# A change to a kernel

A Trainium2 kernel in Tile. Each change is traced through the code before it is run; then its result is given, and at the end why.

## The inputs

From the reference program:

~~~python
kernel_name = 'mk_conv_preact_d4_conv_nhwc16_321fe6'
~~~

The reference program's inputs, by name, type and shape:

~~~text
x: float32 [1024, 16, 16, 16]
L0_conv_core0: float32 [1, 16, 16, 16]
L0_conv_core1: float32 [16, 16, 16, 16]
L0_conv_core2: float32 [16, 16, 16, 1]
L1_conv_conv1_w: float32 [16, 1, 3, 3]
L1_conv_conv1_b: float32 [16]
L1_conv_conv2_w: float32 [16, 1, 3, 3]
L1_conv_conv2_b: float32 [16]
L1_conv_fc0_w: float32 [128, 48]
L1_conv_fc0_b: float32 [128]
L1_conv_fc1_w: float32 [16, 128]
L1_conv_fc1_b: float32 [16]
L2_conv_filters: float32 [3, 3, 16, 16]
L2_conv_bias: float32 [16]
L3_conv_conv1_w: float32 [16, 1, 3, 3]
L3_conv_conv1_b: float32 [16]
L3_conv_conv2_w: float32 [16, 1, 3, 3]
L3_conv_conv2_b: float32 [16]
L3_conv_fc0_w: float32 [128, 48]
L3_conv_fc0_b: float32 [128]
L3_conv_fc1_w: float32 [16, 128]
L3_conv_fc1_b: float32 [16]
~~~

## The kernel

This version passes the check below. Parts that the changes do not touch are left out, as marked.

~~~python
from collections import defaultdict
from contextlib import ExitStack
import concourse.bass as bass
import concourse.tile as tile
from concourse import mybir
from concourse._compat import with_exitstack
from concourse.masks import make_identity
F32 = mybir.dt.float32
BF16 = mybir.dt.bfloat16
AF = mybir.ActivationFunctionType
ALU = mybir.AluOpType
AX = mybir.AxisListType
ENG = mybir.EngineType
ORDERED = {ENG.PE, ENG.DVE, ENG.Activation, ENG.Pool}
PSUM = bass.MemoryType.PSUM
B, S, C = 1024, 16, 16
P = 128
NB = 512
NCH = B // NB
NL = 32
HID = 128
GN_EPS = 1e-5
ALIVE = 0.1
TERMS = [
# ... lines 25 to 34 left out
XPATS = [(0, 1), (2, None), (None, 0), (1, 2)]
# ... lines 36 to 45 left out
    tiles = defaultdict(lambda: [None, None])
# ... lines 47 to 50 left out
TRIPLES = [
# ... lines 52 to 56 left out
NSLOT = 24
def triple(wo):
    k, w = divmod(3 * wo, S)
    if w >= S - 2:
        n = 2 if w == S - 1 else 3
        return n, 12 + 3 * n
    return w % 2, 6 * k + 3 * (w % 2)
def channel(q, k, g):
    return 12 * q + 3 * ((k - g) % 4) + k
@with_exitstack
def conv_preact_kernel(ctx: ExitStack, tc: tile.TileContext, a: dict, out: bass.AP):
    nc = tc.nc
    V, A, G, T = nc.vector, nc.scalar, nc.gpsimd, nc.tensor
    ctx.enter_context(tc.manual_schedule(engines=ORDERED))
    const = ctx.enter_context(tc.tile_pool(name="const", bufs=1))
    big = ctx.enter_context(tc.tile_pool(name="big", bufs=1))
    dram = ctx.enter_context(tc.tile_pool(name="dram", bufs=1, space=bass.MemoryType.DRAM))
    XN = [big.tile([P, NL, NB], F32, tag=f"xn{i}", name=f"xn{i}") for i in range(2)]
    xf = [
        [dram.tile([8, 4, P, NB], F32, tag=f"xf{l}_{n}", name=f"xf{l}_{n}") for n in range(NCH)]
# ... lines 77 to 79 left out
    def stage(es, sb, ps):
        for key, sizes, kw in (("sb", sb, {}), ("ps", ps, {"space": PSUM})):
            p = es.enter_context(
                tc.tile_pool(name=f"{key}{len(pool)}", bufs=1, reuse_waits="tile", **kw)
            )
            pool[key] = p, sizes
        pool[len(pool)] = None
    def work(shape, tag, name, dt=F32):
        p, sizes = pool["sb"]
        return p.tile(shape, dt, tag=tag, name=name, bufs=sizes[tag])
    def bank(shape, tag, name):
        p, sizes = pool["ps"]
        return p.tile(shape, F32, tag=tag, name=name, bufs=sizes[tag])
    def psum(shape, name):
        return bank(shape, shared[0], name)
    flip, on_vector, shared = [0], [False], ["m"]
    def evac(dst, src):
        flip[0] ^= 1
        if flip[0] and not on_vector[0]:
            A.copy(dst, src)
        else:
            V.tensor_copy(dst, src)
    ident = const.tile([P, P], F32, tag="ident", name="ident")
    make_identity(nc, ident)
    def cst(name, shape, dt=F32):
        return const.tile(shape, dt, tag=name, name=name)
# ... lines 106 to 125 left out
        rows = slice(64 * hf, 64 * hf + 64)
# ... lines 127 to 160 left out
    def nca_weights(pre, room):
        L = {}
        fz = dram.tile([3, S + 2, HID], F32, tag=pre + "fz", name=pre + "fz")
        L["wy"] = wy = dram.tile([3, 4, 2, S, NSLOT, HID], F32, tag=pre + "wy", name=pre + "wy")
        L["pack"] = dram.tile([P, 833], F32, tag=pre + "pk", name=pre + "pk")
        flat = room.rearrange("p n b -> p (n b)")
        def tmp(rows, line, lo, n):
            return flat[0:rows, NB * line + lo : NB * line + lo + n]
        fc0n, fc1n = tmp(HID, 0, 0, 48), tmp(16, 0, 64, HID)
# ... lines 170 to 198 left out
        def dense0():
            pt = psum([16, 3, HID], pre + "pt")
            for s in range(3):
                T.transpose(pt[:, s], fc0n[:, 16 * s : 16 * s + 16], ident)
            evac(fc0t, pt.rearrange("p s k -> p (s k)"))
            nc.sync.dma_start(
                fz[:, 1 : S + 1].rearrange("s h k -> h s k"), fc0t.rearrange("p (s k) -> p s k", s=3)
            )
            nc.sync.dma_start(fz[:, 0], zero[0:3])
            nc.sync.dma_start(fz[:, S + 1], zero[0:3])
        def bias_lines():
            pf = psum([48, 3 * HID], pre + "pf")
            T.matmul(pf, ones, fc0t, start=True, stop=True)
            V.tensor_scalar(fcb, pf, cb, None, ALU.mult)
        def bias_rows():
            pb = psum([HID, 256], pre + "pb")
            for s in range(3):
                T.matmul(
                    pb, fcb[:, HID * s : HID * s + HID], ind[:, s], start=s == 0, stop=s == 2
                )
            V.tensor_scalar(pk[:, 512:768], pb, b0, None, ALU.add)
        def dense1():
            pt = psum([P, 16], pre + "pt1")
            T.transpose(pt, fc1n, ident[0:16, 0:16])
            V.memset(pk[:, 768:832], 0.0)
            for par in range(2):
                evac(pk[:, 768 + 48 * par : 784 + 48 * par], pt)
        def xpats():
            xw = pk[:, 0:512].rearrange("p (n k) -> p n k", n=4)
            V.memset(xw, 0.0)
            for n, pat in enumerate(XPATS):
                for v, s in enumerate(pat):
                    if s is not None:
                        nc.sync.dma_start(xw[16 * v : 16 * v + 16, n], fz[s, 1 : S + 1])
            for g in range(1, 4):
                nc.sync.dma_start(xw[32 * g : 32 * g + 32], xw[0:32])
            nc.sync.dma_start(L["pack"], pk)
# ... lines 236 to 252 left out
        def order():
# ... lines 254 to 263 left out
            for n, pats in enumerate(TRIPLES):
                for i, pat in enumerate(pats):
                    for v in range(2):
                        if pat[v] is None:
                            for s in slots(n, i):
                                nc.sync.dma_start(
                                    wy.rearrange("q g v h s k -> v s (q g) h k")[v, s],
                                    zero[0:12].unsqueeze(1).broadcast_to([12, S, HID]),
                                )
        def slots(n, i):
            return [6 * k + 3 * n + i for k in range(3)] if n < 2 else [12 + 3 * n + i]
        def fold(n):
            def go():
                for f in range(2):
                    uses = []
                    for m, pats in enumerate(TRIPLES):
                        for i, pat in enumerate(pats):
                            over = m == 2 and i > 0 or m == 3 and i > 1
                            if over == bool(f):
                                for v in range(2):
                                    if pat[v] == n:
                                        ks = range(3) if m < 2 else [m - 2]
                                        uses += zip(ks, slots(m, i), [v] * 3)
                    if not uses:
                        continue
                    e = fold_e[f]
                    for a2 in range(2):
                        pe = psum([P, NB], pre + "pe")
                        for hh in range(2):
                            h0 = NB * (2 * hh + a2)
                            T.matmul(
                                pe[64 * hh : 64 * hh + 36], tp[:, n, f], fs[:, h0 : h0 + NB],
                                start=True, stop=True,
                            )
                        for hh in range(2):
                            rows = slice(64 * hh, 64 * hh + 36)
                            evac(e[rows, NB * a2 : NB * a2 + NB], pe[rows])
                    for k, s, v in uses:
                        for hh in range(2):
                            r0 = 64 * hh + 12 * k
                            nc.sync.dma_start(
                                wy.rearrange("q g v h s k -> v s (q g) h k")[
                                    v, s, :, 8 * hh : 8 * hh + 8
                                ],
                                e[r0 : r0 + 12].rearrange("p (h k) -> p h k", h=8),
                            )
            return go
        steps = [inputs, 8, dense0, 4, bias_lines, 4, bias_rows, dense1, xpats, taps, 8, order, 4]
        return L, steps + [x for n in range(len(TERMS)) for x in (fold(n), 10)]
    conv = {}
    def conv_weights(room):
        fw = cst("fw", [P, 3, 4, C, 2])
        hw = cst("hw", [P, 3, C, 2])
        b2 = conv["b2"] = cst("b2", [P, 1])
        fn = room[:, 0:384].rearrange("p (y w o) -> p y w o", y=3, w=8)
        hn = cst("hn", [P, 3, C])
        V.memset(room[:, 0:384], 0.0)
        V.memset(hn, 0.0)
        V.memset(hw, 0.0)
        f = a["L2_conv_filters"]
        with nc.allow_non_contiguous_dma(reason="weights"):
            for w in range(8):
                for kw in range(3):
                    if 0 <= w + kw - 1 < 8:
                        wi = w + kw - 1
                        nc.sync.dma_start(
                            fn[32 * (wi // 2) + wi % 2 : 32 * (wi // 2) + 32 : 2, :, w],
                            f[:, kw].rearrange("y i o -> i y o"),
                        )
            nc.sync.dma_start(hn[0:32:2], f[:, 2].rearrange("y i o -> i y o"))
            nc.sync.dma_start(hn[97:128:2], f[:, 0].rearrange("y i o -> i y o"))
            for m in range(4):
                for v in range(2):
                    nc.sync.dma_start(
                        b2[32 * m + v : 32 * m + 32 : 2], a["L2_conv_bias"].unsqueeze(1)
                    )
        def spread():
            for y in range(3):
                V.tensor_copy(fw[:, y], fn[:, y].rearrange("p (w v) o -> p w o v", v=2))
            V.tensor_copy(hw[0:32, :, :, 1], hn[0:32])
            V.tensor_copy(hw[96:128, :, :, 0], hn[96:128])
        conv["fw"] = fw.rearrange("p y w o v -> p y (w o v)")
        conv["hw"] = hw.rearrange("p y o v -> p y (o v)")
        conv["spread"] = spread
    g_dram = dram.tile([S, 16, S, 256], F32, tag="g_dram", name="g_dram")
    w_dram = dram.tile([NL, 2, P, 16 * P], F32, tag="w_dram", name="w_dram")
    c_dram = dram.tile([16, 256], F32, tag="c_dram", name="c_dram")
    def train_setup(room):
        flat = room.rearrange("p n b -> p (n b)")
        c0 = flat[0:16, 14336:14592].rearrange("p (i o) -> p i o", o=S)
        c0n = flat[:, 0:32].rearrange("p (t k) -> p t k", t=2)
        c2 = flat[0:16, 512:768]
        c1n = flat[:, 1024:1536].rearrange("p (t f) -> p t f", t=2)
        nc.sync.dma_start(
            c1n,
            a["L0_conv_core1"].rearrange("k o i q -> (k o) (i q)").rearrange("(t p) f -> p t f", p=P),
        )
        nc.sync.dma_start(c2, a["L0_conv_core2"].rearrange("r o i k -> r (o i k)"))
        nc.sync.dma_start(
            c0n, a["L0_conv_core0"].rearrange("r o i k -> (r o i) k").rearrange("(t p) k -> p t k", p=P)
        )
        c1t = flat[0:16, 2048:6144].rearrange("p (t i m) -> p t i m", t=2, i=S)
        for t in range(2):
            for i2 in range(0, S, 4):
                pt = psum([16, 4, P], "pc1")
                for j in range(4):
                    T.transpose(pt[:, j], c1n[:, t, 16 * (i2 + j) : 16 * (i2 + j) + 16], ident)
                evac(c1t[:, t, i2 : i2 + 4], pt)
        for t in range(2):
            g = flat[:, 6144 + 4096 * t : 10240 + 4096 * t].rearrange("p (o j i) -> p o j i", o=S, j=S)
            for i2 in range(0, S, 2):
                pg = psum([P, 2, S, S], "pg")
                for j in range(2):
                    T.matmul(pg[:, j], c1t[:, t, i2 + j], c2, start=True, stop=True)
                evac(g[:, :, i2 : i2 + 2, :].rearrange("p o j i -> p j o i"), pg)
            nc.sync.dma_start(
                g_dram[:, 8 * t : 8 * t + 8].rearrange("o k q f -> (k q) o f"),
                g.rearrange("p o j i -> p o (j i)"),
            )
        pt = psum([16, 2, P], "pc0")
        for t in range(2):
            T.transpose(pt[:, t], c0n[:, t], ident)
        for t in range(2):
            evac(
                c0[:, :, 8 * t : 8 * t + 8].rearrange("p i o -> p o i"),
                pt[:, t].rearrange("p (o i) -> p o i", i=S),
            )
        nc.sync.dma_start(c_dram, c0.rearrange("p i o -> p (i o)"))
    def line_sum(parts, name, own):
        st = {}
        def first():
            if own:
                st["t"] = parts[0]()
                return add(parts[1])()
            st["t"] = work([P, 2, NB], "t4", name)
            V.tensor_tensor(st["t"], parts[0](), parts[1](), ALU.add)
        def add(p):
            return lambda: V.tensor_tensor(st["t"], st["t"], p(), ALU.add)
        def last():
            st["s"] = work([P, NB], "s", name + "s")
            V.tensor_tensor(st["s"], st["t"][:, 0], st["t"][:, 1], ALU.add)
        return st, [(1.2, first)] + [(1.2, add(p)) for p in parts[2:]] + [(0.8, last)]
    def squares(X, l0, n, on_act):
        def piece(l):
            def go():
                q = work([P, 2, NB], "t4", "sq")
                if on_act:
                    A.activation(q, X[:, l : l + 2], AF.Square)
                else:
                    V.tensor_tensor(q, X[:, l : l + 2], X[:, l : l + 2], ALU.mult)
                return q
            return go
        return [piece(l) for l in range(l0, l0 + n, 2)]
    def each(X, l0, n, m, op):
        def piece(l):
            def go():
                part = X[:, l : l + 2]
                V.tensor_tensor(part, part, m().unsqueeze(1).broadcast_to([P, 2, NB]), op)
            return (1.2, go)
        return [piece(l) for l in range(l0, l0 + n, 2)]
    def held(st):
        def copy():
            st["m"] = work([P, NB], "s", "m")
            A.copy(st["m"], st["p"])
        return [1, copy, 1]
    def rstd(st):
        def root():
            st["t"] = work([P, NB], "s", "t")
            A.activation(st["t"], st["ve"], AF.Sqrt)
        def newton():
            ve, t = st["ve"], st["t"]
            r = st["r"] = work([P, NB], "n", "r")
            V.reciprocal(r, t)
            V.tensor_tensor(t, r, r, ALU.mult)
            V.tensor_tensor(t, t, ve, ALU.mult)
            V.tensor_scalar(t, t, -0.5, 1.5, ALU.mult, ALU.add)
            V.tensor_tensor(r, r, t, ALU.mult)
        return [2, root, 3, (6, newton)]
    def norm_lines(X, gm, on_act=True):
        parts = [lambda l=l: X[:, l : l + 2] for l in range(0, NL, 2)]
        s1, steps = line_sum(parts, "s1", False)
        s2, more = line_sum(squares(X, 0, NL, on_act), "s2", True)
        st = {}
        def mean():
            st["p"] = psum([P, NB], "pmean")
            T.matmul(st["p"], gm, s1["s"], start=True, stop=True)
        def var():
            st["v"] = psum([P, NB], "pvar")
            T.matmul(st["v"], gm, s2["s"], start=True, stop=True)
        def keep():
            st["ve"] = work([P, NB], "n", "ve")
            V.tensor_scalar(st["ve"], st["v"], GN_EPS, None, ALU.add)
        steps = steps + [2, mean] + held(st) + each(X, 0, NL, lambda: st["m"], ALU.subtract)
        steps += more + [2, var, 1, keep] + rstd(st)
        return steps + each(X, 0, NL, lambda: st["r"], ALU.mult)
    def norm_cw(X, on_act):
        steps, st = [], {}
        for q in range(4):
            l0 = 8 * q
            parts = [lambda l=l: X[:, l : l + 2] for l in range(l0, l0 + 8, 2)]
            s1, more1 = line_sum(parts, "s1", False)
            s2, more2 = line_sum(squares(X, l0, 8, on_act), "s2", True)
            def mean(q=q, s1=s1):
                st["p"] = psum([P, NB], "pmean")
                T.matmul(st["p"], gm_cw, s1["s"], start=True, stop=True)
            def var(q=q, s2=s2):
                st["v"] = psum([P, NB], "pvar")
                rows = slice(32 * q, 32 * q + 32)
                T.matmul(
                    st["v"][rows], gv_cw.rearrange("p f j -> p (f j)"), s2["s"],
                    start=True, stop=True,
                )
            def keep(q=q):
                if q == 0:
                    st["ve"] = work([P, NB], "n", "ve")
                rows = slice(32 * q, 32 * q + 32)
                V.tensor_scalar(st["ve"][rows], st["v"][rows], GN_EPS, None, ALU.add)
            steps += more1 + [2, mean] + held(st) + each(X, l0, 8, lambda: st["m"], ALU.subtract)
            steps += more2 + [2, var, 1, keep]
        def spread(q):
            def go():
                st["p"] = psum([P, NB], "pr")
                rows = slice(32 * q, 32 * q + 32)
                T.matmul(st["p"], sel[rows], st["r"][rows], start=True, stop=True)
            return go
        steps += rstd(st) + [4]
        for q in range(4):
            steps += [spread(q)] + held(st) + each(X, 8 * q, 8, lambda: st["m"], ALU.mult)
        return steps
    def load_wc(X, src):
        return [
            lambda wh=wh, h=h: nc.sync.dma_start(X[:, 16 * wh + h : 16 * wh + h + 2], rows_wc(src, wh, h, 2))
            for wh in range(2)
            for h in range(0, S, 2)
        ]
    def load_cw(X, src):
        return [
            lambda q=q, w=w: nc.sync.dma_start(
                X[:, 8 * q + w : 8 * q + w + 2], src[w : w + 2, q].rearrange("w p b -> p w b")
            )
            for q in range(4)
            for w in range(0, 8, 2)
        ]
    def tile_cw(t, i):
        return t[i % 8, i // 8]
    def rows_wc(t, wh, h, n=1):
        t = t[4 * wh : 4 * wh + 4].rearrange("w q (c h) b -> (w q c) h b", h=S)
        return t[:, h : h + n]
    def rows_in(t, w):
        return t[w // 2].rearrange("q (c v h) b -> v (q c) h b", v=2, h=S)[w % 2]
    def input_steps(X, n):
        steps = []
        def load(h, xs):
            for bg in range(4):
                b0 = n * NB + bg * P
                x = work([P, 4, S, C], "xi", "xin")
                nc.sync.dma_start(
                    x.rearrange("p h w c -> p (h w c)"),
                    a["x"][b0 : b0 + P, h : h + 4].rearrange("b h w c -> b (h w c)"),
                )
                xs.append(x)
        def turn(h, j, wh, xs):
            pt = psum([P, 4, P], "ptin")
            for bg in range(4):
                T.transpose(
                    pt[:, bg], xs[bg][:, j, 8 * wh : 8 * wh + 8].rearrange("p w c -> p (w c)"), ident
                )
            evac(X[:, 16 * wh + h + j], pt.rearrange("p g b -> p (g b)"))
        for h in range(0, S, 4):
            xs = []
            steps += [lambda h=h, xs=xs: load(h, xs), 8]
            for j in range(4):
                for wh in range(2):
                    steps.append(lambda h=h, j=j, wh=wh, xs=xs: turn(h, j, wh, xs))
        for w in range(S):
            steps.append(
                lambda w=w: nc.sync.dma_start(
                    rows_in(xf[0][n], w),
                    X[16 * (w % 8) : 16 * (w % 8) + 16, 16 * (w // 8) : 16 * (w // 8) + 16],
                )
            )
        return steps
    def output_steps(n):
        steps = []
        def load(h, st):
            st["x"] = work([P, 2, NB], "xs", "xs")
            st["o"] = work([P, 4, 2, P], "xo", "xo")
            for w in range(S):
                nc.sync.dma_start(
                    st["x"][16 * (w % 8) : 16 * (w % 8) + 16, w // 8], rows_in(xf[4][n], w)[:, h]
                )
        def turn(bg, st):
            pt = psum([P, 2, P], "ptout")
            for wh in range(2):
                T.transpose(pt[:, wh], st["x"][:, wh, bg * P : bg * P + P], ident)
            evac(st["o"][:, bg], pt)
        def store(h, st):
            nc.sync.dma_start(
                out[n * NB : n * NB + NB, h].rearrange("(g b) w c -> b g (w c)", g=4),
                st["o"].rearrange("p g w c -> p g (w c)"),
            )
# ... lines 565 to 573 left out
    def layer_train(X, n):
        st = {}
        def gload(i):
            q, w2 = divmod(i, 8)
            g = st["g", i // 2] = work([P, 4, 256], "gq", "gq")
            for r in range(4):
                nc.sync.dma_start(
                    g[32 * r : 32 * r + 16], g_dram[4 * q + r, :, 2 * w2 : 2 * w2 + 4]
                )
        def wload(i, ih):
            w = st["w", i, ih] = work([P, S, 4, 2, S], "w", "w")
            if n > 0:
                nc.sync.dma_start(w.rearrange("p i c v o -> p (i c v o)"), w_dram[i, ih])
        def build(i, ih):
# ... lines 588 to 600 left out
            nc.sync.dma_start(w_dram[i, ih], w.rearrange("p i c v o -> p (i c v o)"))
        def fetch(i):
            st["r", i] = work([P, NB], "r", "res0")
            nc.sync.dma_start(st["r", i], tile_cw(xf[0][n], i))
        def prepare(i, k):
            if i >= NL:
                return
            if n > 0:
                if k in (0, 4):
                    wload(i, k // 4)
                return
            if k == 0 and i % 2 == 1 and i + 1 < NL:
                gload(i + 1)
            if k in (0, 4):
                build(i, k // 4)
        def start():
            if n == 0:
                st["c0"] = work([P, 256], "c0", "c0")
                for r in range(4):
                    nc.sync.dma_start(st["c0"][32 * r : 32 * r + 16], c_dram)
                gload(0)
            for k in range(8):
                prepare(0, k)
            fetch(0)
        def piece(i, k):
            def go():
                if k == 0:
                    st["po"] = bank([P, NB], "o", "po0")
                po = st["po"]
                for j in range(4 * k, 4 * k + 4):
                    ih, i1 = divmod(j, S)
                    T.matmul(
                        po, st["w", i, ih][:, i1].rearrange("p c v o -> p (c v o)"),
                        X[:, 16 * ih + i1], start=j == 0, stop=j == NL - 1,
                    )
                prepare(i + 1, k)
                if k == 0 and i + 1 < NL:
                    fetch(i + 1)
                if k == 7:
                    r = st["r", i]
                    V.tensor_tensor(r, r, po, ALU.add)
                    nc.sync.dma_start(tile_cw(xf[1][n], i), r)
            return go
        return start, [piece(i, k) for i in range(NL) for k in range(8)]
    def layer_conv(X, n):
        st = {}
        def start():
            fetch(0)
        def fetch(h):
            for wh in range(2):
                r = st["r", wh, h] = work([P, NB], "r", "res2")
                nc.sync.dma_start(r.unsqueeze(1), rows_wc(xf[2][n], wh, h))
        def pieces(h):
            ys = [y for y in range(3) if 0 <= h + y - 1 < S]
            def inner(y):
                for wh in range(2):
                    T.matmul(
                        st["po", h][wh], conv["fw"][:, y], X[:, 16 * wh + h + y - 1],
                        start=y == ys[0], stop=y == ys[-1],
                    )
            def first():
                if h + 1 < S:
                    fetch(h + 1)
                st["po", h] = [bank([P, NB], "o", "po2") for _ in range(2)]
                inner(ys[0])
            def across():
                for y in ys[1:-1]:
                    inner(y)
                for y in ys:
                    for wh in range(2):
                        rows, cols = (slice(0, 32), slice(96, 128))[:: 1 - 2 * wh]
                        T.matmul(
                            st["po", h][wh][cols], conv["hw"][rows, y],
                            X[rows, 16 * (1 - wh) + h + y - 1], start=False, stop=False,
                        )
                if h > 0:
                    finish(h - 1)
            def last():
                inner(ys[-1])
                if h == S - 1:
                    finish(h)
            return [first, across, last]
        def finish(h):
            for wh in range(2):
                r = st["r", wh, h]
                V.scalar_tensor_tensor(r, st["po", h][wh], conv["b2"], r, ALU.add, ALU.add)
                nc.sync.dma_start(rows_wc(xf[3][n], wh, h), r.unsqueeze(1))
        return start, [x for h in range(S) for x in pieces(h)]
    def layer_nca(X, n, l, L, xo=None):
        st = {}
        quads = [(q, w2, v) for q in range(4) for w2 in range(8) for v in range(2)]
        AHEAD, FAR = 2, 3
        BANKS, SKEW = 6, (0, 1, 2, 1)
        def rows_of(q, w2, v):
            return [16 * (4 * q + j) + 2 * w2 + v for j in range(4)]
        def weights(m):
            if m >= len(quads):
                return
            q, w2, v = quads[m]
            slot = triple(2 * w2 + v)[1]
            if q > 0:
                st["wq", m] = work([P, 3, HID], "wq", "wq")
                nc.sync.dma_start(
                    st["wq", m],
                    L["wy"][q - 1].rearrange("g v h s k -> (g v h) s k")[:, slot : slot + 3],
                )
        def lines(m):
            if m >= len(quads) or triple(2 * quads[m][1] + quads[m][2])[0] < 2:
                return
            nx = st["nx", m] = work([P, 2, NB], "nx", "nx")
            for r in rows_of(*quads[m]):
                tiles = row_tiles(r)
                g = tiles[0][0] % 4
                over = [t[0] % C for t in tiles if t[0] % 4 != g]
                c, n1 = over[0], len(over)
                nc.sync.dma_start(
                    nx[32 * g : 32 * g + 32, 0:n1],
                    X[32 * (c % 4) : 32 * (c % 4) + 32, 8 * (c // 4) : 8 * (c // 4) + n1],
                )
        def fetch(i):
            r = st["r", *divmod(i, 8)] = work([P, NB], "r", "res1")
            nc.sync.dma_start(r, tile_cw(xf[l][n], i))
        def start():
            st["m"] = work([P, 8, NB], "mask", "mask", BF16)
            for m in range(AHEAD):
                weights(m)
            for m in range(FAR):
                lines(m)
        def fc1(q, w2, v, hid):
            if v == 0:
                st["po"] = bank([P, NB], "o", "po1")
            po = st["po"]
            for j in range(4):
                T.matmul(
                    po[32 * j : 32 * j + 32], nca["w1"][:, v], hid[j], start=v == 0, stop=v == 1
                )
            if v == 1:
                finish(q, w2, po)
        def finish(q, w2, po):
            if q == 0:
                V.tensor_scalar(
                    st["f", w2][64:96], po[96:128], nca["b1"][96:128], ALIVE, ALU.add, ALU.is_gt
                )
            u = st["u", q, w2] = work([P, NB], "u", "u")
            V.scalar_tensor_tensor(u, po, nca["b1"], X[:, 8 * q + w2], ALU.add, ALU.add)
            if q > 0:
                residual(q, w2)
                return
            def masked():
                for w in range(w2 - 1 if w2 else 0, 8 if w2 == 7 else w2):
                    mask(w)
                    residual(0, w)
            after(2, masked)
        def flags(w2):
            f = st["f", w2] = work([P, NB], "f", "flags", BF16)
            V.tensor_scalar(f[96:128], X[96:128, w2], ALIVE, None, ALU.is_gt)
        def mask(w2):
            m = st["m"][:, w2]
            cnt = []
            for rg in (slice(96, 128), slice(64, 96)):
                pc = bank([P, NB], "h", "pcnt")
                ds = [d for d in range(3) if 0 <= w2 + d - 1 < 8]
                for d in ds:
                    T.matmul(
                        pc, alive_w[rg, d].rearrange("p c v h -> p (c v h)"),
                        st["f", w2 + d - 1][rg], start=d == ds[0], stop=d == ds[-1],
                    )
                cnt.append(pc)
            V.tensor_scalar(m, cnt[0], 0.5, None, ALU.is_gt)
            V.scalar_tensor_tensor(m, cnt[1], 0.5, m, ALU.is_gt, ALU.mult)
        def residual(q, w2):
            u, r = st["u", q, w2], st["r", q, w2]
            G.tensor_tensor(u, u, st["m"][:, w2], ALU.mult)
            G.tensor_tensor(r, r, u, ALU.add)
            if xo is None:
                nc.sync.dma_start(tile_cw(xf[l + 1][n], 8 * q + w2), r)
                return
            after(5, lambda: turn(q, w2, r))
        def turn(q, w2, r):
            pt = psum([P, 4, 4, 2, S], "ptx")
            for bg in range(4):
                T.transpose(
                    pt[:, bg].rearrange("p c v h -> p (c v h)"), r[:, bg * P : bg * P + P], ident
                )
            for v in range(2):
                evac(
                    xo[:, :, :, 2 * w2 + v, 4 * q : 4 * q + 4].rearrange("p g h c -> p g c h"),
                    pt[:, :, :, v],
                )
        later = []
        def after(n, fn):
            later.append((st["slot"] + n, fn))
        def plan():
            todo = [[] for _ in range(4)]
            for m, quad in enumerate(quads):
                for j, r in enumerate(rows_of(*quad)):
                    todo[row_tiles(r)[0][0] % 4].append((m, j, row_tiles(r)))
            left, ready = [4] * len(quads), [0.0] * len(quads)
            now, evacs, free_at, t, begun, f = [None] * 4, 0.0, [], 0, 0, 0
            while f < len(quads):
                if left[f] == 0 and ready[f] <= t:
                    yield f
                    f, t = f + 1, t + 1
# ... lines 804 to 806 left out
                for g in range(4):
                    if now[g] is None and todo[g] and begun >= SKEW[g] and todo[g][0][0] <= f + 2:
                        if len(free_at) + sum(x is not None for x in now) < BANKS:
                            now[g] = [*todo[g].pop(0), 0]
                    if now[g] is not None:
                        m, j, tiles, k = now[g]
                        out.append((m, j, k))
                        now[g][3] += 1
                        if k == len(tiles) - 1:
                            evacs = max(evacs, t + 1.15) + 0.75
                            free_at.append(evacs)
                            left[m], ready[m], now[g] = left[m] - 1, max(ready[m], evacs), None
                yield out
                t, begun = t + 1, begun + 1
        def step(slot):
            def go():
                t = st["slot"]
                if isinstance(slot, int):
                    q, w2, v = quads[slot]
                    fc1(q, w2, v, [st["hid", slot, j] for j in range(4)])
                else:
                    for x in slot:
                        tile_of_row(*x)
                due = [fn for n, fn in later if n <= t]
                later[:] = [x for x in later if x[0] > t]
                for fn in due:
                    fn()
                st["slot"] = t + 1
            return go
        def tile_of_row(m, j, k):
            q, w2, v = quads[m]
            r = rows_of(q, w2, v)[j]
            tiles = row_tiles(r)
            if k == 0:
                if st.setdefault("begun", -1) < m:
                    st["begun"] = m
                    weights(m + AHEAD)
                    lines(m + FAR)
                    if v == 0:
                        fetch(8 * q + w2)
                        if q == 0:
                            flags(w2)
                st["ph", m, j] = bank([P, NB], "h", "ph")
            ph = st["ph", m, j]
            ch, pair, pat = tiles[k]
            g = tiles[0][0] % 4
            rg = slice(32 * g, 32 * g + 32)
            if ch < C:
                w = nca["xw"][rg, XPATS.index(pat)]
            else:
                w = st["wq", m][rg, TRIPLES[triple(2 * w2 + v)[0]].index(pat)]
            x = X[rg, 8 * (ch % C // 4) + pair] if ch % 4 == g else st["nx", m][rg, pair]
            T.matmul(ph, w, x, start=k == 0, stop=k == len(tiles) - 1)
            if k == len(tiles) - 1:
                h = st["hid", m, j] = work([P, NB], "hid", "hid")
                A.activation(h, ph, AF.Relu, bias=nca["bt"][:, r : r + 1])
        def rest():
            while later:
                step([])()
        st["slot"] = 0
        return start, [step(slot) for slot in plan()] + [rest]
    def run(layer, loads=(), bg=(), lo=0.0, hi=1.0, by=0.0):
        start, main = layer
        start()
        loads, done = list(loads), 0
        bg = [b if isinstance(b, tuple) else (b, None) if not callable(b) else (1, b) for b in bg]
        total, spent, n = sum(b[0] for b in bg), 0.0, 0
        for i, step in enumerate(main):
            step()
            part = (i + 1) / len(main)
            while done < len(loads) and done < len(loads) * part / (by or 1e-9):
                loads[done]()
                done += 1
            part = (part - lo) / (hi - lo)
            while n < len(bg) and (spent < total * part or i == len(main) - 1):
                spent += bg[n][0]
                if bg[n][1] is not None:
                    bg[n][1]()
                n += 1
    def put(L):
        return lambda: nc.sync.dma_start(pack, L["pack"])
    X0, X1 = XN
    gn = dict(t4=3, s=2, n=2)
    with ExitStack() as es:
        stage(es, dict(gn, xi=12), dict(m=8))
        train_setup(X1)
        for step in input_steps(X0, 0) + norm_lines(X0, gm_in):
            step = step[1] if isinstance(step, tuple) else step
            if callable(step):
                step()
    L1, make1 = nca_weights("L1_conv_", X1[:, 0:16])
    L3, make3 = nca_weights("L3_conv_", X1[:, 16:32])
    with ExitStack() as es:
        stage(es, dict(gn, w=3, gq=2, r=2, xi=4, t4=2, c0=1), dict(o=2, w=4, m=2))
        run(
            layer_train(X0, 0),
            (),
            [lambda: conv_weights(X1[:, 8]), 20, lambda: conv["spread"]()] + make1 + make3
            + input_steps(X1, 1) + norm_lines(X1, gm_in),
        )
        run(layer_train(X1, 1), [put(L1)] + load_cw(X0, xf[1][0]), norm_cw(X0, True), 0.2, by=0.15)
    nca_sb = dict(t4=2, s=2, n=2, wq=5, mask=1, f=5, hid=8, u=2, r=3, nx=2)
    nca_ps = dict(h=6, o=2)
    conv_sb, conv_ps = dict(gn, r=6), dict(o=6, m=2)
    on_vector[0] = True
    with ExitStack() as es:
        shared[0] = "o"
        stage(es, nca_sb, nca_ps)
        run(layer_nca(X0, 0, 1, L1), load_cw(X1, xf[1][1]), norm_cw(X1, False), 0.2, by=0.3)
        run(
            layer_nca(X1, 1, 1, L1), load_wc(X0, xf[2][0]), norm_lines(X0, gm_wc, False), 0.2, by=0.3
        )
    with ExitStack() as es:
        shared[0] = "m"
        stage(es, conv_sb, conv_ps)
        run(layer_conv(X0, 0), load_wc(X1, xf[2][1]), norm_lines(X1, gm_wc), 0.15, 0.97, by=0.2)
        run(
            layer_conv(X1, 1), [put(L3)] + load_cw(X0, xf[3][0]), norm_cw(X0, True), 0.15, 0.97, by=0.2
        )
    with ExitStack() as es:
        shared[0] = "o"
        stage(es, nca_sb, nca_ps)
        run(layer_nca(X0, 0, 3, L3), load_cw(X1, xf[3][1]), norm_cw(X1, False), 0.2, by=0.3)
    with ExitStack() as es:
        stage(es, dict(nca_sb, xs=2, xo=2), nca_ps)
        xo = X0.rearrange("p n b -> p (n b)").rearrange("p (g h w c) -> p g h w c", g=4, h=S, w=S)
        run(layer_nca(X1, 1, 3, L3, xo), (), output_steps(0))
        for h in range(0, S, 8):
            for g in range(4):
# ... lines 936 to 940 left out
_INS = ["x", "L0_conv_core0", "L0_conv_core1", "L0_conv_core2"]
# ... lines 942 to 944 left out
def kernel(**inputs):
    import numpy as _np
    import concourse.bacc as _bacc
    from concourse.bass_utils import run_bass_kernel_spmd as _run
    nc = _bacc.Bacc("TRN2", target_bir_lowering=False, num_devices=1)
    arrays, args = {}, {}
    for name in _INS:
        v = _np.ascontiguousarray(inputs[name])
        arrays[f"in_{name}_dram"] = v
        args[name] = nc.dram_tensor(
            f"in_{name}_dram", v.shape, mybir.dt.from_np(v.dtype), kind="ExternalInput"
        ).ap()
    out = nc.dram_tensor("out_0_dram", (B, S, S, C), F32, kind="ExternalOutput").ap()
# ... lines 958 to 962 left out
~~~

## The check

Each version is built for the chip and then run in the instruction-level simulator with its race detector on. The run must end, and the outputs must be finite and agree with the reference within bounds. A version can fail by a data race, a semaphore race, a deadlock, NaN or inf, wrong values, a read of memory that it has not written, or a refusal by the build. The simulator fills memory that was never written with NaN and refuses most reads of bytes that still belong to an earlier tile. Tile gives a tile its slot at its first write; tiles of one tag take their slots in the order in which the code first writes them, while other ready work may be reordered; a deadlock over slots is found when the kernel is built.

## Change 1, to the kernel above

~~~diff
--- before.py
+++ after.py
@@ -310,15 +310,15 @@
             return go
         steps = [inputs, 8, dense0, 4, bias_lines, 4, bias_rows, dense1, xpats, taps, 8, order, 4]
         return L, steps + [x for n in range(len(TERMS)) for x in (fold(n), 10)]
-    conv = {}
+    conv_dram = dram.tile([P, 480], F32, tag="conv_dram", name="conv_dram")
+    b2 = cst("b2", [P, 1])
     def conv_weights(room):
-        fw = cst("fw", [P, 3, 4, C, 2])
-        hw = cst("hw", [P, 3, C, 2])
-        b2 = conv["b2"] = cst("b2", [P, 1])
-        fn = room[:, 0:384].rearrange("p (y w o) -> p y w o", y=3, w=8)
-        hn = cst("hn", [P, 3, C])
-        V.memset(room[:, 0:384], 0.0)
-        V.memset(hn, 0.0)
+        flat = room.rearrange("p n b -> p (n b)")
+        fn = flat[:, 0:384].rearrange("p (y w o) -> p y w o", y=3, w=8)
+        hn = flat[:, 384:432].rearrange("p (y o) -> p y o", y=3)
+        fw = flat[:, 512:896].rearrange("p (y w o v) -> p y w o v", y=3, w=4, v=2)
+        hw = flat[:, 896:992].rearrange("p (y o v) -> p y o v", y=3, v=2)
+        V.memset(flat[:, 0:432], 0.0)
         V.memset(hw, 0.0)
         f = a["L2_conv_filters"]
         with nc.allow_non_contiguous_dma(reason="weights"):
@@ -342,9 +342,8 @@
                 V.tensor_copy(fw[:, y], fn[:, y].rearrange("p (w v) o -> p w o v", v=2))
             V.tensor_copy(hw[0:32, :, :, 1], hn[0:32])
             V.tensor_copy(hw[96:128, :, :, 0], hn[96:128])
-        conv["fw"] = fw.rearrange("p y w o v -> p y (w o v)")
-        conv["hw"] = hw.rearrange("p y o v -> p y (o v)")
-        conv["spread"] = spread
+            nc.sync.dma_start(conv_dram, flat[:, 512:992])
+        return spread
     g_dram = dram.tile([S, 16, S, 256], F32, tag="g_dram", name="g_dram")
     w_dram = dram.tile([NL, 2, P, 16 * P], F32, tag="w_dram", name="w_dram")
     c_dram = dram.tile([16, 256], F32, tag="c_dram", name="c_dram")
@@ -389,7 +388,7 @@
                 pt[:, t].rearrange("p (o i) -> p o i", i=S),
             )
         nc.sync.dma_start(c_dram, c0.rearrange("p i o -> p (i o)"))
-    def line_sum(parts, name, own):
+    def line_sum(parts, name, own, dear=False):
         st = {}
         def first():
             if own:
@@ -402,7 +401,8 @@
         def last():
             st["s"] = work([P, NB], "s", name + "s")
             V.tensor_tensor(st["s"], st["t"][:, 0], st["t"][:, 1], ALU.add)
-        return st, [(1.2, first)] + [(1.2, add(p)) for p in parts[2:]] + [(0.8, last)]
+        x = 1.2 if dear else 0.0
+        return st, [(1.2 + 2 * x, first)] + [(1.2 + x, add(p)) for p in parts[2:]] + [(0.8, last)]
     def squares(X, l0, n, on_act):
         def piece(l):
             def go():
@@ -421,11 +421,17 @@
                 V.tensor_tensor(part, part, m().unsqueeze(1).broadcast_to([P, 2, NB]), op)
             return (1.2, go)
         return [piece(l) for l in range(l0, l0 + n, 2)]
-    def held(st):
+    def held(st, q=0):
         def copy():
-            st["m"] = work([P, NB], "s", "m")
-            A.copy(st["m"], st["p"])
-        return [1, copy, 1]
+            st["m", q] = work([P, NB], "s", "m")
+            A.copy(st["m", q], st["p"])
+        return (0, copy)
+    def woven(steps, *more):
+        out = []
+        for i, step in enumerate(steps):
+            out.append(step)
+            out += [(0, x) if callable(x) else x for n, x in more if n == i + 1]
+        return out
     def rstd(st):
         def root():
             st["t"] = work([P, NB], "s", "t")
@@ -442,7 +448,7 @@
     def norm_lines(X, gm, on_act=True):
         parts = [lambda l=l: X[:, l : l + 2] for l in range(0, NL, 2)]
         s1, steps = line_sum(parts, "s1", False)
-        s2, more = line_sum(squares(X, 0, NL, on_act), "s2", True)
+        s2, more = line_sum(squares(X, 0, NL, on_act), "s2", True, not on_act)
         st = {}
         def mean():
             st["p"] = psum([P, NB], "pmean")
@@ -453,42 +459,53 @@
         def keep():
             st["ve"] = work([P, NB], "n", "ve")
             V.tensor_scalar(st["ve"], st["v"], GN_EPS, None, ALU.add)
-        steps = steps + [2, mean] + held(st) + each(X, 0, NL, lambda: st["m"], ALU.subtract)
-        steps += more + [2, var, 1, keep] + rstd(st)
+        steps = steps + [5, mean, 2, held(st), 2] + each(X, 0, NL, lambda: st["m", 0], ALU.subtract)
+        steps += more + [5, var, 2, keep] + rstd(st)
         return steps + each(X, 0, NL, lambda: st["r"], ALU.mult)
     def norm_cw(X, on_act):
-        steps, st = [], {}
+        st = {}
+        sums, sq, mean, var, keep, spread = [], [], [], [], [], []
         for q in range(4):
             l0 = 8 * q
             parts = [lambda l=l: X[:, l : l + 2] for l in range(l0, l0 + 8, 2)]
             s1, more1 = line_sum(parts, "s1", False)
-            s2, more2 = line_sum(squares(X, l0, 8, on_act), "s2", True)
-            def mean(q=q, s1=s1):
+            s2, more2 = line_sum(squares(X, l0, 8, on_act), "s2", True, not on_act)
+            sums.append(more1)
+            sq.append(each(X, l0, 8, lambda q=q: st["m", q], ALU.subtract) + more2)
+            rows = slice(32 * q, 32 * q + 32)
+            def mean_q(s1=s1):
                 st["p"] = psum([P, NB], "pmean")
                 T.matmul(st["p"], gm_cw, s1["s"], start=True, stop=True)
-            def var(q=q, s2=s2):
+            def var_q(rows=rows, s2=s2):
                 st["v"] = psum([P, NB], "pvar")
-                rows = slice(32 * q, 32 * q + 32)
                 T.matmul(
                     st["v"][rows], gv_cw.rearrange("p f j -> p (f j)"), s2["s"],
                     start=True, stop=True,
                 )
-            def keep(q=q):
-                if q == 0:
+            def keep_q(rows=rows):
+                if rows.start == 0:
                     st["ve"] = work([P, NB], "n", "ve")
-                rows = slice(32 * q, 32 * q + 32)
                 V.tensor_scalar(st["ve"][rows], st["v"][rows], GN_EPS, None, ALU.add)
-            steps += more1 + [2, mean] + held(st) + each(X, l0, 8, lambda: st["m"], ALU.subtract)
-            steps += more2 + [2, var, 1, keep]
-        def spread(q):
-            def go():
+            def spread_q(rows=rows):
                 st["p"] = psum([P, NB], "pr")
-                rows = slice(32 * q, 32 * q + 32)
                 T.matmul(st["p"], sel[rows], st["r"][rows], start=True, stop=True)
-            return go
-        steps += rstd(st) + [4]
+            mean.append(mean_q)
+            var.append(var_q)
+            keep.append(keep_q)
+            spread.append(spread_q)
+        steps = sums[0] + woven(sums[1], (2, mean[0]), (3, held(st, 0))) + [1] + sq[0]
+        for q in (1, 2):
+            steps += woven(
+                sums[q + 1], (2, var[q - 1]), (3, mean[q]), (4, keep[q - 1]), (4, held(st, q))
+            ) + [2] + sq[q][:4]
+            if q == 1:
+                steps += sq[q][4:]
+        steps += woven(sq[2][4:], (2, mean[3]), (3, held(st, 3)))
+        steps += woven(sq[3], (2, var[2]), (4, keep[2])) + [5, var[3], 2, keep[3]]
+        steps += rstd(st) + [4, spread[0], 2, held(st, 0), 2]
         for q in range(4):
-            steps += [spread(q)] + held(st) + each(X, 8 * q, 8, lambda: st["m"], ALU.mult)
+            mul = each(X, 8 * q, 8, lambda q=q: st["m", q], ALU.mult)
+            steps += woven(mul, (2, spread[q + 1]), (3, held(st, q + 1))) if q < 3 else mul
         return steps
     def load_wc(X, src):
         return [
@@ -642,9 +659,15 @@
                     nc.sync.dma_start(tile_cw(xf[1][n], i), r)
             return go
         return start, [piece(i, k) for i in range(NL) for k in range(8)]
+    conv = {}
     def layer_conv(X, n):
         st = {}
         def start():
+            if n == 0:
+                conv["w"] = w = work([P, 480], "cv", "convw")
+                nc.sync.dma_start(w, conv_dram)
+                conv["fw"] = w[:, 0:384].rearrange("p (y m) -> p y m", y=3)
+                conv["hw"] = w[:, 384:480].rearrange("p (y m) -> p y m", y=3)
             fetch(0)
         def fetch(h):
             for wh in range(2):
@@ -661,6 +684,8 @@
             def first():
                 if h + 1 < S:
                     fetch(h + 1)
+                if h > 1:
+                    store(h - 2)
                 st["po", h] = [bank([P, NB], "o", "po2") for _ in range(2)]
                 inner(ys[0])
             def across():
@@ -679,12 +704,16 @@
                 inner(ys[-1])
                 if h == S - 1:
                     finish(h)
+                    store(h - 1)
+                    store(h)
             return [first, across, last]
         def finish(h):
             for wh in range(2):
                 r = st["r", wh, h]
-                V.scalar_tensor_tensor(r, st["po", h][wh], conv["b2"], r, ALU.add, ALU.add)
-                nc.sync.dma_start(rows_wc(xf[3][n], wh, h), r.unsqueeze(1))
+                V.scalar_tensor_tensor(r, st["po", h][wh], b2, r, ALU.add, ALU.add)
+        def store(h):
+            for wh in range(2):
+                nc.sync.dma_start(rows_wc(xf[3][n], wh, h), st["r", wh, h].unsqueeze(1))
         return start, [x for h in range(S) for x in pieces(h)]
     def layer_nca(X, n, l, L, xo=None):
         st = {}
@@ -773,9 +802,9 @@
             G.tensor_tensor(u, u, st["m"][:, w2], ALU.mult)
             G.tensor_tensor(r, r, u, ALU.add)
             if xo is None:
-                nc.sync.dma_start(tile_cw(xf[l + 1][n], 8 * q + w2), r)
-                return
-            after(5, lambda: turn(q, w2, r))
+                after(10, lambda: nc.sync.dma_start(tile_cw(xf[l + 1][n], 8 * q + w2), r))
+            else:
+                after(8, lambda: turn(q, w2, r))
         def turn(q, w2, r):
             pt = psum([P, 4, 4, 2, S], "ptx")
             for bg in range(4):
@@ -886,7 +915,7 @@
     def put(L):
         return lambda: nc.sync.dma_start(pack, L["pack"])
     X0, X1 = XN
-    gn = dict(t4=3, s=2, n=2)
+    gn = dict(t4=3, s=3, n=2)
     with ExitStack() as es:
         stage(es, dict(gn, xi=12), dict(m=8))
         train_setup(X1)
@@ -894,6 +923,7 @@
             step = step[1] if isinstance(step, tuple) else step
             if callable(step):
                 step()
+    ctx.enter_context(tc.manual_schedule(engines={ENG.SP}))
     L1, make1 = nca_weights("L1_conv_", X1[:, 0:16])
     L3, make3 = nca_weights("L3_conv_", X1[:, 16:32])
     with ExitStack() as es:
@@ -901,13 +931,13 @@
         run(
             layer_train(X0, 0),
             (),
-            [lambda: conv_weights(X1[:, 8]), 20, lambda: conv["spread"]()] + make1 + make3
+            [lambda: conv.update(s=conv_weights(X1[:, 8:10])), 20, lambda: conv["s"]()] + make1 + make3
             + input_steps(X1, 1) + norm_lines(X1, gm_in),
         )
         run(layer_train(X1, 1), [put(L1)] + load_cw(X0, xf[1][0]), norm_cw(X0, True), 0.2, by=0.15)
-    nca_sb = dict(t4=2, s=2, n=2, wq=5, mask=1, f=5, hid=8, u=2, r=3, nx=2)
+    nca_sb = dict(t4=2, s=3, n=2, wq=5, mask=1, f=5, hid=8, u=2, r=3, nx=2)
     nca_ps = dict(h=6, o=2)
-    conv_sb, conv_ps = dict(gn, r=6), dict(o=6, m=2)
+    conv_sb, conv_ps = dict(gn, s=3, r=8, cv=1), dict(o=6, m=2)
     on_vector[0] = True
     with ExitStack() as es:
         shared[0] = "o"
~~~

### Trace

1. Hunks in order.
   - `conv_dram`, a [P, 480] DRAM tile, is new, and `b2` via `cst` moves out of `conv_weights`. `conv_weights` now stages in `flat` of X1 lines 8 and 9: fn 0:384, hn 384:432, fw 512:896, hw 896:992. `spread` ends with a store to `conv_dram`.
   - `line_sum` step costs get `dear`. `held` stores `st["m", q]`. `woven` interleaves steps. `norm_cw` is reordered, and `norm_lines` gets longer pauses.
   - `layer_conv` loads `convw` (tag cv). Stores move to `store(h)`, called at `first` of h+2.
   - `residual`'s store moves into `after(10, ...)`, and `turn` goes from 5 to 8.
   - `s` goes from 2 to 3, conv `r` from 6 to 8, and `cv=1` is added. NCA `r=3` is unchanged.
   - `tc.manual_schedule(engines={ENG.SP})` is entered before the NCA weights.

2. Staging bytes. `room` is X1[:, 8:10], so `flat` has 1024 columns. hw is 896:992, and 3*16*2 = 96. The store reads 512:992, 480 columns, which equals 384+96. fw is written whole by three copies that split 128 columns as w, o, v. hw is zeroed by `V.memset(hw, 0.0)` and then partly overwritten. Nothing unwritten is stored.
   Do make1 and make3 write lines 8 and 9? make1 has room X1[:, 0:16], which includes lines 8 and 9. It runs after `spread` in the list, so wherever it writes X1 bytes that the store reads, dependency tracking orders it behind the store. Closed.

3. conv views. `w[:, 0:384].rearrange("p (y m) -> p y m", y=3)` gives m=128, and 96/3 gives m=32. Both match the matmul columns of 128 and 32. `conv["w"]` is made when n == 0 and used for n=1 in the same stage. `b2` is filled in `conv_weights` by eight DMAs: m 0..3 times v 0..1 covers rows 32m+v with step 2, so all 128. Closed.

4. Slots of `s` in `norm_cw`. sums[0] last takes s1(0). In sums[1], mean[0] comes after step 2 and held 0 after step 3 takes m0. Then sums[1]'s last takes s1(1), the third. s1(0) is free after mean[0]. sq[0] reads m0 and takes s2(0) in s1(0)'s slot. In sums[2], var[0] is at 2, mean[1] at 3 and held 1 at 4, where m0 is already consumed, so m1 fits. Each release precedes the next need in code order, for q=1 as for q=2. Closed.

5. conv `r`. At `first` of h, fetch(h+1) is issued before store(h-2). Live pairs are h-2, h-1, h and h+1: 4*2 = 8 slots. fetch(h+1) reuses the pair of h-3, whose store was issued at `first` of h-1, so it precedes on SP. At h=5, fetch(6) reuses pair 2, stored at h=4. Fits exactly.

6. layer_train `r=2`. fetch(i+1) comes at k=0 of i, and store(i-1) came at k=7 of i-1. The store is earlier in SP order. Fits.

7. NCA `r=3` with SP now in program order. `fetch(8*q+w2)` first-writes r when the quad with v == 0 begins, and the slot frees only after its last reader, now the delayed store. Is store(0) emitted before fetch(3)?
   Slot count for q=0: channels are at most 11, so rows use `xw` with two tiles each. In `plan`, four evacuations of 0.75 per quad set a period of about 3 slots. First quad: rows end at t = 1, 2, 2, 3; evacs 2.9, 3.9, 4.65, 6.15; fc1(0) at about t=7. After that come about 10, 13 and 16 for quads 1, 2 and 3.

8. Store of tile 0. With q == 0, `finish` for w2=0 runs at quad 1 and schedules `masked`, whose range(0, 0) is empty. For w2=1, at quad 3 (t about 16), `after(2, masked)` fires at 18, and mask(0) and residual(0, 0) run. Then `after(10, ...)` puts the DMA at about 28.

9. Fetch of tile 3. Quad 6 has w2=3, v=0. It may begin once `todo[g][0][0] <= f + 2`, that is f = 4, from t of about 17. Its evacuations are due around 21 to 24, so its first tile comes by about 20. fetch(3) is therefore emitted near 17 to 20, some seven slots or more before store(0). Lines 804 to 806 of `plan` are left out, but quad 6 would have to wait past 28 to reverse this, twelve slots after fc1(3), while a quad takes three.

10. Result of the order. Tiles 0, 1 and 2 hold all three slots of tag r. fetch(3) on SP needs tile 0's slot. That slot waits for tile 0's store, a later SP instruction of the same ordered engine. The cycle has length two and needs no unlucky timing. Previously the store was issued at residual, and SP was outside ORDERED, so the scheduler could take a ready store ahead of a blocked fetch. Even with the store at t of about 18, freedom on SP removed the cycle. Now nothing does.

11. Later q. For q>0 residual runs at fc1(2i+1) and the store ten slots on, while quad 2i+6 begins roughly 12 slots on with a period near 4. That is near balance and decides nothing beyond step 10. In the last layer, `turn` at 8 delays the release of r on PE, while SP sits at a fetch with later `lines` loads behind it. That is a second possible cycle of the same kind.

12. Weighing. Staging, conv weights, `s` slots and conv `r` close. The NCA fetch/store order with r=3 under in-order SP does not, in the first `layer_nca` run. Tile resolves slots while building, so the forecast is a deadlock over slots found by the build. The left-out plan lines and the exact effect of the nested manual schedule are the remaining doubt.

Verdict before the run: it deadlocks (chance of passing: 12 in 100).

### Result

The version deadlocked.

~~~text
DeadlockException: Deadlock detected!
Tile res1_5720 (needed by I-5721, InstDMACopy from kernel.py::751) is waiting for a slot of tag 'r' of pool 'sb4' (bufs=3); all of that tag's slots are held by res1_5563, res1_5602, res1_5658.
If the tiles on a line above must be live at the same time, raise bufs= for their tag or give some of them another tag.
  line 988, in kernel: with tile.TileContext(nc) as tc:
~~~

## Trying a fix

Steps 9 and 10 found it: res1_5720, first written by I-5721, is the fourth fetch, and res1_5563, res1_5602, res1_5658 hold tag 'r' of sb4 (bufs=3). The repair emits each fetch after the third-previous tile's store, or `turn`, without spending more SBUF.

~~~diff
--- before.py
+++ after.py
@@ -756,4 +756,6 @@
             for m in range(FAR):
                 lines(m)
+            for i in range(3):
+                fetch(i)
         def fc1(q, w2, v, hid):
             if v == 0:
@@ -798,12 +800,23 @@
             V.tensor_scalar(m, cnt[0], 0.5, None, ALU.is_gt)
             V.scalar_tensor_tensor(m, cnt[1], 0.5, m, ALU.is_gt, ALU.mult)
+        waiting = []
+        def release(i):
+            while i in waiting:
+                k = waiting.pop(0)
+                kq, kw = divmod(k, 8)
+                if xo is None:
+                    nc.sync.dma_start(tile_cw(xf[l + 1][n], k), st["r", kq, kw])
+                else:
+                    turn(kq, kw, st["r", kq, kw])
+                if k + 3 < NL:
+                    fetch(k + 3)
         def residual(q, w2):
+            i = 8 * q + w2
+            release(i - 3)
             u, r = st["u", q, w2], st["r", q, w2]
             G.tensor_tensor(u, u, st["m"][:, w2], ALU.mult)
             G.tensor_tensor(r, r, u, ALU.add)
-            if xo is None:
-                after(10, lambda: nc.sync.dma_start(tile_cw(xf[l + 1][n], 8 * q + w2), r))
-            else:
-                after(8, lambda: turn(q, w2, r))
+            waiting.append(i)
+            after(10 if xo is None else 8, lambda: release(i))
         def turn(q, w2, r):
             pt = psum([P, 4, 4, 2, S], "ptx")
@@ -872,8 +885,6 @@
                     weights(m + AHEAD)
                     lines(m + FAR)
-                    if v == 0:
-                        fetch(8 * q + w2)
-                        if q == 0:
-                            flags(w2)
+                    if v == 0 and q == 0:
+                        flags(w2)
                 st["ph", m, j] = bank([P, NB], "h", "ph")
             ph = st["ph", m, j]
~~~

Three fetches fill the three slots; every later fetch follows, in code order, the last reader of the tile it replaces, so SP no longer waits on its own later store. `release(i - 3)` in `residual` guarantees the tile exists there. The slot plan and background pacing stay as they were. Remaining doubts are a hidden second cycle, most likely over PSUM tag o, where `woven` holds pvar and pmean beside `po`, the left-out `output_steps` order, and SBUF space. Chance of passing: 66 in 100.

The patched version passed the check.

The build passes, so the order over tag 'r' is cured: the fetch of tile k+3 now follows, in code order, the store or `turn` of tile k. The deferred store and SP order stay. It gives up part of the fetch's lead, and `release(i - 3)` may cut a deferral short. The `turn` branch was changed in the same way, but no run tested it alone. The patched version was not run on a chip.

## Why change 1 failed

A queue in program order cannot pass an instruction that waits for a slot, so the instruction that frees that slot must neither come later in the same queue nor depend on anything later in it. The rule comes from `manual_schedule` with `ENG.SP` and from a tile keeping its slot until its last reader. Before the change SP was outside `ORDERED`, so a ready store could pass a waiting fetch, and the store was issued in `residual` itself.

On a chip. The build stops while the instructions are being ordered, so no program exists and nothing reaches a chip.

The trace in hindsight. The forecast was right, by the real cause. Steps 8 to 10 decided it, and they hold. Step 4 leaves out that s1(2) is first written just before m1; the slots freed by var[0] and mean[1] still leave room, so its conclusion holds. The slot times in steps 7 to 9 assumed two tiles per row, though `row_tiles` and part of `plan` are left out. The gate and the fc1 order show only that the early fetch is permitted; that a fetch did come before the store it needed is borne out by the message. Step 11's "roughly 12 slots" is a guess of the same kind: the printed gate lets quad 2i+6 begin right after fc1(2i+3), about 8 slots on at that step's own period of 4, which is before the store. The result settles the doubt about nested manual scheduling on SP. Step 11's second cycle, through `turn` at 8, was never reached in the failing version; the patched version keeps the 8 slots as a usual delay but issues the fetch after `turn`, with `r=3`, and builds.

To carry over. When a queue is put into program order, or instructions in an ordered queue are moved, list that queue's instructions in emitted order. For each one that must wait for a slot, check that the last reader that frees the slot neither comes later in that queue nor depends on anything later in it.
